# A change to a kernel

A Trainium2 kernel in raw Bass. Each change is traced through the code before it is run; then its result is given, and at the end why.

## The inputs

From the reference program:

~~~python
kernel_name = 'mk_gnn_ffn_d1_gnn_r32_1a6ee2'
~~~

The reference program's inputs, by name, type and shape:

~~~text
x: float32 [10000, 512]
src: int32 [5000]
dst: int32 [5000]
edge_weight: float32 [5000]
L0_gnn_w1: float32 [512, 512]
L0_gnn_w2: float32 [512, 512]
L0_gnn_w3: float32 [512, 512]
L0_gnn_b1: float32 [512]
L0_gnn_b2: float32 [512]
L0_gnn_b3: float32 [512]
L0_ffn_Wg: float32 [512, 8]
L0_ffn_W: float32 [8, 512, 64]
L0_ffn_V: float32 [8, 512, 64]
L0_ffn_W2: float32 [8, 64, 512]
~~~

## The kernel

This version passes the check below. Parts that the changes do not touch are left out, as marked.

~~~python
from contextlib import ExitStack
import concourse.bass as bass
from concourse import mybir
F32 = mybir.dt.float32
F32R = mybir.dt.float32r
I32 = mybir.dt.int32
U32 = mybir.dt.uint32
ALU = mybir.AluOpType
ACT = mybir.ActivationFunctionType
P = 128
LEAD = 9
EPS = 1e-5
EDGE_SLOTS = 4
class At:
    def __init__(self, turn, place, unroll):
        self.turn, self.place, self.unroll = turn, place, unroll
        self.n = turn * unroll + place
    def plus(self, k):
        turns, place = divmod(self.place + k, self.unroll)
        return At(self.turn + turns, place, self.unroll)
    def within(self, count):
        return not isinstance(self.n, int) or 0 <= self.n < count
    def beyond(self, count):
        return isinstance(self.n, int) and self.n >= count
    def is_first(self):
        return isinstance(self.n, int) and self.n == 0
def pair(n):
    return At(n // 2, n % 2, 2)
def four(n):
    return At(n // EDGE_SLOTS, n % EDGE_SLOTS, EDGE_SLOTS)
def after(eng, sem, count):
    if not isinstance(count, int) or count > 0:
        eng.wait_ge(sem, count)
def after_apart(eng, *waits):
    if isinstance(waits[0][1], int):
        for sem, count in waits:
            after(eng, sem, count)
        return
    counts = [eng.snap(count) for _, count in waits]
    for count in counts:
        eng.compute_val(count)
    eng.wait_ge(waits[0][0], 1)
    for (sem, _), count in zip(waits, counts):
        eng.wait_ge(sem, count)
def gnn_experts_kernel(nc, x, src_rows, src_cols, dst_cols, val_cols, w1, w2, w3, b1, b2, b3,
                       wg, wW, wV, wO, out):
    ROWS, D = x.shape
    TILES = ROWS // P
    C = D // P
    EDGE_TILES = src_cols.shape[1]
    NE = wg.shape[1]
    FE = D // NE
    SPARE = ROWS
    X_RING = LEAD + 4
    FILL_ROWS = 512
    FILLS = (ROWS + P) // FILL_ROWS
    assert D == 512 and ROWS % P == 0 and (TILES - LEAD) % 2 == 0 and LEAD % 2 == 1
    assert EDGE_TILES % EDGE_SLOTS == 0 and (ROWS + P) % FILL_ROWS == 0 and FILLS >= 2 * LEAD + 2
    agg = nc.dram_tensor("agg", (ROWS + P, D), F32, kind="Internal").ap()
    with ExitStack() as ctx:
        def sb(name, shape, dt=F32):
            return ctx.enter_context(nc.sbuf_tensor(name, shape, dt))
        def sem(name):
            return ctx.enter_context(nc.semaphore(name))
        ident = sb("ident", [P, P])
        before = sb("before", [P, P])
# ... lines 67 to 71 left out
        b2_all = sb("b2_all", [P, D])
        b3_all = sb("b3_all", [P, D])
        stage = [sb(f"stage{i}", [P, C, D]) for i in range(2)]
# ... lines 75 to 77 left out
        w2p, w3p, wWp, wVp = parts("w2"), parts("w3"), parts("wW"), parts("wV")
        wg_parts = sb("wg_parts", [P, C, 2 * NE], F32R)
        wg_raw = sb("wg_raw", [P, C, NE])
        weights = [(w3, w3p), (w2, w2p), (w1, w1O), (wW, wWp), (wV, wVp), (wO, w1O)]
        W3, W2, W1, WW, WV, WO = range(len(weights))
        x_ring = sb("x_ring", [P, X_RING, D])
        t_ring = sb("t_ring", [P, LEAD, D])
        g_ring = sb("g_ring", [P, LEAD, D])
        xn = sb("xn", [P, D])
        xnT = [(sb(f"xnT_hi{i}", [P, C, P], F32R), sb(f"xnT_lo{i}", [P, C, P], F32R)) for i in range(2)]
        a_st = sb("a_st", [P, 6])
        a_mv = sb("a_mv", [P, 2])
        a_rs = sb("a_rs", [P, 1])
        work = sb("work", [P, 10, D])
        edge_x = [work[:, i, :] for i in range(4)]
        edge_xn = work[:, 4, :]
        edge_msg = [work[:, 5 + i, :] for i in range(4)]
        b1_all = work[:, 9, :]
        agg_in = [work[:, i, :] for i in range(2)]
        diff, mixed, x1n, z_tanh, act, h = (work[:, 2 + i, :] for i in range(6))
        out_sb = [work[:, 8 + i, :] for i in range(2)]
        workr = [sb(f"workr{i}", [P, D], F32R) for i in range(4)]
        edge_hi, edge_lo = workr[0], workr[1]
        def chunked(a):
            return a[:, :].rearrange("p (c m) -> p c m", c=C)
        x1nT = (chunked(workr[0]), chunked(workr[1]))
        hT = (chunked(workr[2]), chunked(workr[3]))
        sumT = xnT
        same = [sb(f"same{i}", [P, P], F32R) for i in range(2)]
        same_before = sb("same_before", [P, P])
        src_row = [sb(f"src_row{i}", [P, P], I32) for i in range(4)]
        src_i = sb("src_i", [P, EDGE_TILES], I32)
        dst_i = sb("dst_i", [P, EDGE_TILES], I32)
        val = sb("val", [P, EDGE_TILES])
        src_f = sb("src_f", [P, EDGE_TILES])
        to_spare = sb("to_spare", [P, EDGE_TILES])
        target = sb("target", [P, EDGE_TILES], I32)
        dst_idx = [sb(f"dst_idx{i}", [P, 1], I32) for i in range(4)]
        src_idx = [sb(f"src_idx{i}", [P, 1], I32) for i in range(4)]
        earlier = sb("earlier", [P, 1])
# ... lines 118 to 122 left out
        b_st = sb("b_st", [P, 6])
        b_mv = sb("b_mv", [P, 2])
        b_rs = sb("b_rs", [P, 1])
        logit_parts_T = sb("logit_parts_T", [2 * NE, P])
        logit_parts = sb("logit_parts", [P, 2 * NE])
        logit = sb("logit", [P, NE])
        best = sb("best", [P, 8])
        best_i = sb("best_i", [P, 8], U32)
        best_f = sb("best_f", [P, 2])
        gap = sb("gap", [P, 1])
        e2 = sb("e2", [P, 1])
        total = sb("total", [P, 1])
        share = sb("share", [P, 2])
        gw1 = sb("gw1", [P, NE])
        gw2 = sb("gw2", [P, NE])
        gw = sb("gw", [P, NE])
        bank = [ctx.enter_context(nc.psum_tensor(f"bank{i}", [P, D], F32)) for i in range(8)]
        p_xnT_hT, p_x1nT, p_gate, p_trans, p_zw, p_zv, p_y, p_logit = bank
        p_sumT = [p_zw, p_zv]
        p_msg = [p_y, p_logit]
        p_logit_T = p_logit[0:2 * NE, 0:P]
        p_logit_rows = p_logit[:, P:P + 2 * NE]
        consts_ld = sem("consts_ld")
        edges_ld = sem("edges_ld")
        b1_ld = sem("b1_ld")
        filled = sem("filled")
        stage_ld = [sem(f"stage_ld{i}") for i in range(2)]
        wg_ld = sem("wg_ld")
        w_hi = sem("w_hi")
# ... lines 152 to 155 left out
        ident_rdy = sem("ident_rdy")
# ... lines 157 to 159 left out
        expert_rdy = sem("expert_rdy")
        src_f_rdy = sem("src_f_rdy")
        to_spare_rdy = sem("to_spare_rdy")
        x_ld = [sem(f"x_ld{i}") for i in range(2)]
        a_stats = sem("a_stats")
        a_moments = sem("a_moments")
        a_var = sem("a_var")
        a_rstd = sem("a_rstd")
        xn_rdy = sem("xn_rdy")
        xnT_ps = sem("xnT_ps")
        xnT_hi = sem("xnT_hi")
        xnT_lo = sem("xnT_lo")
        gate_ps = sem("gate_ps")
        trans_ps = sem("trans_ps")
        gate_sb = sem("gate_sb")
        gate_tanh = sem("gate_tanh")
        trans_sb = sem("trans_sb")
# ... lines 177 to 194 left out
        msg_ps = sem("msg_ps")
# ... lines 196 to 232 left out
        hT_ps = sem("hT_ps")
        hT_hi = sem("hT_hi")
        hT_lo = sem("hT_lo")
# ... lines 236 to 240 left out
        def _(sp):
            def load_weight(i):
                after(sp, w_lo, i - 1)
                sp.dma_start(stage[i % 2][:, :, :],
                             weights[i][0].rearrange("(c p) n -> p c n", p=P)).then_inc(stage_ld[i % 2], 16)
            def load_x(t):
                sp.dma_start(x_ring[:, t.n % X_RING, :], x[bass.ds(t.n * P, P), :]).then_inc(x_ld[t.place], 16)
            def fill(i):
                sp.dma_start(agg[i * FILL_ROWS:(i + 1) * FILL_ROWS, :].rearrange("(a p) d -> p a d", p=P),
                             b1_all.unsqueeze(1).to_broadcast([P, FILL_ROWS // P, D])).then_inc(filled, 16)
            def load_src_row(k):
                after(sp, same_rdy, k.n - EDGE_SLOTS + 1)
                sp.dma_start(src_row[k.place][:, :],
                             src_rows[bass.ds(k.n * P, P)].partition_broadcast(P)).then_inc(src_row_ld[k.place], 16)
            def load_agg(u):
                sp.dma_start(agg_in[u.place], agg[bass.ds(u.n * P, P), :]).then_inc(agg_ld[u.place], 16)
            load_x(pair(0))
            load_weight(W3)
            sp.dma_start(b1_all, b1.partition_broadcast(P)).then_inc(b1_ld, 16)
            load_weight(W2)
            load_x(pair(1))
            sp.dma_start(b3_all[:, :], b3.partition_broadcast(P)).then_inc(consts_ld, 16)
            sp.dma_start(b2_all[:, :], b2.partition_broadcast(P)).then_inc(consts_ld, 16)
            for edge_in, at in ((src_i, src_cols), (dst_i, dst_cols), (val, val_cols)):
                sp.dma_start(edge_in[:, :], at).then_inc(edges_ld, 16)
            sp.wait_ge(b1_ld, 16)
            fill(0)
            fill(1)
            for t in range(LEAD):
                after(sp, a_stats, t + 1)
                load_x(pair(t + 2))
                if t == 2:
                    load_weight(W1)
                if t == 3:
                    for k in range(EDGE_SLOTS):
                        load_src_row(four(k))
                for i in range(2 * t + 2, min(2 * t + 4, FILLS)):
                    fill(i)
            for i in range(2 * LEAD + 2, FILLS):
                fill(i)
            for k in range(EDGE_SLOTS, 2 * EDGE_SLOTS):
                load_src_row(four(k))
# ... lines 283 to 294 left out
            def rows(u):
                t = u.plus(LEAD)
                if u.plus(3).within(TILES):
                    after(sp, mixed_rdy, u.n + 2)
                    load_agg(u.plus(3))
                if t.plus(2).within(TILES):
                    after_apart(sp, (a_stats, t.n + 1), (out_rdy, u.n - 1))
                    load_x(t.plus(2))
                if u.plus(-1).within(TILES):
                    store_out(u.plus(-1))
            def store_out(v):
                after(sp, out_rdy, v.n + 1)
                sp.dma_start(out[bass.ds(v.n * P, P), :], out_sb[v.place]).then_inc(out_st[v.place], 16)
            rows(pair(0))
            rows(pair(1))
# ... lines 310 to 315 left out
            for place in range(2):
                sp.wait_ge(out_st[place], 16 * ((TILES + 1 - place) // 2))
        @block.gpsimd
        def _(pool):
            nc.gpsimd.memset(ident[:, :], 0.0).then_inc(memset_done, 1)
            nc.gpsimd.memset(before[:, :], 1.0).then_inc(memset_done, 1)
            nc.gpsimd.iota(expert_i[:, :], pattern=[[1, NE]], base=0, channel_multiplier=0).then_inc(iota_rdy, 1)
            nc.gpsimd.iota(spare_i[:, :], pattern=[[1, 1]], base=SPARE, channel_multiplier=1).then_inc(iota_rdy, 1)
            nc.gpsimd.memset(minus_half[:, :], -0.5).then_inc(memset_done, 1)
            pool.wait_ge(memset_done, 3)
            nc.gpsimd.affine_select(out=ident[:, :], in_=ident[:, :], compare_op=ALU.not_equal, fill=1.0,
                                    base=0, pattern=[[-1, P]], channel_multiplier=1).then_inc(ident_rdy, 1)
            nc.gpsimd.affine_select(out=before[:, :], in_=before[:, :], compare_op=ALU.is_gt, fill=0.0,
                                    base=0, pattern=[[-1, P]], channel_multiplier=1).then_inc(before_rdy, 1)
            def rstd(mv, rs, moments, n, var_rdy, done):
                after_apart(pool, (moments, n + 1))
                nc.gpsimd.tensor_scalar(rs[:, :], mv[:, 1:2], EPS, None, ALU.add).then_inc(var_rdy, 1)
                after(pool, var_rdy, n + 1)
                nc.gpsimd.tensor_tensor(rs[:, :], rs[:, :], minus_half[:, :], ALU.pow).then_inc(done, 1)
            def gather(k):
                after_apart(pool, (dst_idx_rdy, k.n + 1), (edge_xn_rdy, k.n - EDGE_SLOTS + 1))
                pool.indirect_dma_start(
                    out=edge_x[k.place], out_offset=None, in_=x,
                    in_offset=bass.IndirectOffsetOnAxis(ap=dst_idx[k.place][:, 0:1], axis=0),
                ).then_inc(gathered[k.place], 16)
            rstd(a_mv, a_rs, a_moments, 0, a_var, a_rstd)
            with pool.Fori(0, LEAD - EDGE_SLOTS) as t:
                rstd(a_mv, a_rs, a_moments, t + 1, a_var, a_rstd)
            for k in range(EDGE_SLOTS):
                gather(four(k))
                rstd(a_mv, a_rs, a_moments, LEAD - EDGE_SLOTS + k + 1, a_var, a_rstd)
            def edge_rstd(k):
                p = k.place % 2
                after(pool, e_var, k.n + 1)
                nc.gpsimd.tensor_tensor(e_rs[p][:, :], e_mv[p][:, 1:2], minus_half[:, :],
                                        ALU.pow).then_inc(e_rstd, 1)
            def edges(k):
                if k.plus(6).within(EDGE_TILES):
                    gather(k.plus(6))
                if k.plus(4).within(EDGE_TILES):
                    edge_rstd(k.plus(4))
                after_apart(pool, (src_idx_rdy, k.n + 1), (msg_sb, k.n + 1), (added, k.n * 16))
                pool.indirect_dma_start(
                    out=agg, out_offset=bass.IndirectOffsetOnAxis(ap=src_idx[k.place][:, 0:1], axis=0),
                    in_=edge_msg[k.place], in_offset=None, bounds_check=ROWS + P - 1, compute_op=ALU.add,
                ).then_inc(added, 16)
            for k in range(4):
                edge_rstd(four(k))
            for k in (4, 5):
                gather(four(k))
            pool.wait_ge(filled, 16 * FILLS)
            for k in range(EDGE_SLOTS):
                edges(four(k))
            with pool.Fori(1, EDGE_TILES // EDGE_SLOTS - 2) as q:
# ... lines 370 to 377 left out
            def rows(u):
                t = u.plus(LEAD)
                if t.beyond(TILES) and u.plus(2).within(TILES):
                    x1(u.plus(2))
                after(pool, hT_ps, u.n)
                after(pool, act_rdy, u.n + 1)
                after(pool, gw_rdy, u.n + 1)
                nc.gpsimd.tensor_tensor(
                    h.rearrange("p (e f) -> p e f", e=NE), act.rearrange("p (e f) -> p e f", e=NE),
                    gw[:, :].unsqueeze(2).to_broadcast([P, NE, FE]), ALU.mult).then_inc(h_rdy, 1)
                if t.within(TILES):
                    x1(u.plus(2))
                if t.plus(1).within(TILES):
                    rstd(a_mv, a_rs, a_moments, t.n + 1, a_var, a_rstd)
                if u.plus(2).within(TILES):
                    rstd(b_mv, b_rs, b_moments, u.n + 2, b_var, b_rstd)
            for u in range(2):
# ... lines 395 to 403 left out
        @block.scalar
        def _(act_e):
            def weight_hi(i):
                act_e.wait_ge(stage_ld[i % 2], 16 * (i // 2 + 1))
                nc.scalar.activation(weights[i][1][0][:, :, :], stage[i % 2][:, :, :], ACT.Copy).then_inc(w_hi, 1)
            def xnT_high(t):
                after(act_e, trans_ps, t.n - 1)
                after(act_e, xnT_ps, t.n + 1)
                nc.scalar.activation(xnT[t.place][0][:, :, :], chunked(p_xnT_hT), ACT.Copy).then_inc(xnT_hi, 1)
            def gate_act(t):
                after(act_e, gate_sb, t.n + 1)
                ring = g_ring[:, t.n % LEAD, :]
                nc.scalar.activation(ring, ring, ACT.Tanh, scale=0.5).then_inc(gate_tanh, 1)
            def gather_index(k):
                after(act_e, gathered[k.place], 16 * k.turn)
                nc.scalar.activation(dst_idx[k.place][:, :], dst_i[:, bass.ds(k.n, 1)],
                                     ACT.Copy).then_inc(dst_idx_rdy, 1)
            weight_hi(W3)
            xnT_high(pair(0))
            weight_hi(W2)
            def ahead(t):
                xnT_high(t.plus(1))
                gate_act(t)
            ahead(pair(0))
            ahead(pair(1))
# ... lines 429 to 452 left out
            def edges(k):
                if k.plus(1).within(EDGE_TILES):
                    sumT_high(k.plus(1))
                if k.plus(2).within(EDGE_TILES):
                    edge_high(k.plus(2))
                if k.plus(6).within(EDGE_TILES):
                    gather_index(k.plus(6))
                if k.within(EDGE_TILES):
                    message(k)
# ... lines 462 to 465 left out
                    edges(At(q, place, EDGE_SLOTS))
            for k in range(EDGE_TILES - 2 * EDGE_SLOTS, EDGE_TILES):
                edges(four(k))
            xnT_high(pair(LEAD))
            weight_hi(WW)
            weight_hi(WV)
            act_e.wait_ge(wg_ld, 16)
            nc.scalar.activation(wg_parts[:, :, 0:NE], wg_raw[:, :, :], ACT.Copy).then_inc(wg_hi, 1)
            def x1nT_high(u):
                after(act_e, x1nT_ps, u.n + 1)
                nc.scalar.activation(x1nT[0], chunked(p_x1nT), ACT.Copy).then_inc(x1nT_hi, 1)
            def second_share(u):
                after(act_e, gap_rdy, u.n + 1)
                nc.scalar.activation(e2[:, :], gap[:, :], ACT.Exp).then_inc(e2_rdy, 1)
            def hT_high(v):
                after(act_e, hT_ps, v.n + 1)
                nc.scalar.activation(hT[0], chunked(p_xnT_hT), ACT.Copy).then_inc(hT_hi, 1)
            def rows(u):
                t = u.plus(LEAD)
                if u.plus(-1).within(TILES):
                    hT_high(u.plus(-1))
                after(act_e, logit_T_ps, u.n + 1)
                nc.scalar.activation(logit_parts_T[:, :], p_logit_T, ACT.Copy).then_inc(logit_T_sb, 1)
                after(act_e, silu_rdy, u.n)
                after(act_e, zw_ps, u.n + 1)
                nc.scalar.activation(z_tanh, p_zw[:, :], ACT.Tanh, scale=0.5).then_inc(z_tanh_rdy, 1)
                if t.beyond(TILES):
                    second_share(u)
                if t.within(TILES) and not u.is_first():
                    xnT_high(t)
                if u.plus(1).within(TILES):
                    x1nT_high(u.plus(1))
                if t.within(TILES):
                    second_share(u)
                if t.within(TILES):
                    gate_act(t)
# ... lines 502 to 512 left out
        def _(dve):
            def f32(a):
                return a.bitcast(F32)
            def low_part(out, whole, high, have_high, count, done):
                after(dve, have_high, count)
                nc.vector.tensor_tensor(out, whole, f32(high), ALU.subtract).then_inc(done, 1)
            def weight_lo(i):
                hi, lo = weights[i][1]
                low_part(lo[:, :, :], stage[i % 2][:, :, :], hi[:, :, :], w_hi, i + 1, w_lo)
            def a_moments_of(t):
                after(dve, x_ld[t.place], 16 * (t.turn + 1))
                nc.vector.bn_stats(a_st[:, :], x_ring[:, t.n % X_RING, :]).then_inc(a_stats, 1)
                after_apart(dve, (a_stats, t.n + 1))
                nc.vector.bn_aggr(a_mv[:, :], a_st[:, :]).then_inc(a_moments, 1)
            def a_norm(t):
                after(dve, a_rstd, t.n + 1)
                nc.vector.tensor_scalar(xn[:, :], x_ring[:, t.n % X_RING, :], a_mv[:, 0:1], a_rs[:, :],
                                        ALU.subtract, ALU.mult).then_inc(xn_rdy, 1)
            def xnT_low(t):
                hi, lo = xnT[t.place]
                low_part(lo[:, :, :], chunked(p_xnT_hT), hi[:, :, :], xnT_hi, t.n + 1, xnT_lo)
            def gate_bias(t):
                after(dve, gate_ps, t.n + 1)
                nc.vector.tensor_tensor(g_ring[:, t.n % LEAD, :], p_gate[:, :], b3_all[:, :],
                                        ALU.add).then_inc(gate_sb, 1)
            def trans_bias(t):
                after(dve, trans_ps, t.n + 1)
                nc.vector.tensor_tensor(t_ring[:, t.n % LEAD, :], p_trans[:, :], b2_all[:, :],
                                        ALU.add).then_inc(trans_sb, 1)
            a_moments_of(pair(0))
            a_norm(pair(0))
            weight_lo(W3)
            xnT_low(pair(0))
            weight_lo(W2)
            dve.wait_ge(consts_ld, 32)
            def ahead(t):
                a_moments_of(t.plus(1))
                a_norm(t.plus(1))
                gate_bias(t)
                if not (isinstance(t.n, int) and t.n == LEAD - 1):
                    xnT_low(t.plus(1))
                trans_bias(t)
            with dve.Fori(0, LEAD // 2) as i:
                ahead(At(i, 0, 2))
                ahead(At(i, 1, 2))
            dve.wait_ge(iota_rdy, 2)
# ... lines 559 to 613 left out
            def edges(k):
                k1, k2, k4 = k.plus(1), k.plus(2), k.plus(4)
                has2, has4 = k2.within(EDGE_TILES), k4.within(EDGE_TILES)
                if has2:
                    e_scale_of(k2)
                    same_target(k2)
                    e_norm(k2)
                    count_earlier(k2)
                if has4:
                    e_stats_of(k4)
                if k1.within(EDGE_TILES):
                    sumT_low(k1)
                if has2:
                    target_shift(k2)
                    edge_low(k2)
                if has4:
                    e_moments_of(k4)
                if has2:
                    target_of(k2)
                if has4:
                    e_variance(k4)
            for k in range(2):
                e_stats_of(four(k))
                e_moments_of(four(k))
                e_variance(four(k))
            a_moments_of(pair(LEAD))
            a_norm(pair(LEAD))
            gate_bias(pair(LEAD - 1))
            edges(four(-2))
            trans_bias(pair(LEAD - 1))
            for k in range(-1, EDGE_SLOTS):
# ... lines 645 to 647 left out
                    edges(At(q, place, EDGE_SLOTS))
            for k in range(EDGE_TILES - EDGE_SLOTS, EDGE_TILES):
                edges(four(k))
            xnT_low(pair(LEAD))
            weight_lo(WW)
            weight_lo(WV)
            low_part(wg_parts[:, :, NE:], wg_raw[:, :, :], wg_parts[:, :, 0:NE], wg_hi, 1, wg_lo)
# ... lines 655 to 676 left out
            def x1nT_low(u):
                low_part(x1nT[1], chunked(p_x1nT), x1nT[0], x1nT_hi, u.n + 1, x1nT_lo)
            def hT_low(v):
                low_part(hT[1], chunked(p_xnT_hT), hT[0], hT_hi, v.n + 1, hT_lo)
            def activate(u):
                after(dve, h_rdy, u.n)
                after(dve, z_tanh_rdy, u.n + 1)
                nc.vector.scalar_tensor_tensor(act, z_tanh, 1.0, p_zw[:, :], ALU.add,
                                               ALU.mult).then_inc(silu_rdy, 1)
# ... lines 686 to 723 left out
            def rows(u):
                t = u.plus(LEAD)
                if not u.is_first():
                    xnT_low(t)
                activate(u)
                multiply(u)
                logits(u)
                x1nT_low(u.plus(1))
                shares(u)
                if not u.is_first():
                    residual(u.plus(-1))
                mix(u.plus(2))
                if t.plus(1).within(TILES):
                    a_moments_of(t.plus(1))
                gate_bias(t)
                if t.plus(1).within(TILES):
                    a_norm(t.plus(1))
                b_moments_of(u.plus(2))
                trans_bias(t)
                hT_low(u)
                b_norm(u.plus(2))
# ... lines 745 to 778 left out
        def _(pe):
            def product(ps, lhsT, rhs):
                terms = [(lhsT[a], rhs[b], c) for c in range(C) for a, b in ((0, 0), (0, 1), (1, 0))]
                for n, (a, b, c) in enumerate(terms):
                    last = nc.tensor.matmul(ps, a[:, c, :], b[:, c, :], start=n == 0, stop=n == len(terms) - 1)
                return last
            def transposed(ps, rows):
                for c in range(C):
                    last = nc.tensor.transpose(ps[:, c * P:(c + 1) * P], rows[:, c * P:(c + 1) * P], ident[:, :])
                return last
            def xn_transpose(t, v):
                if v is not None:
                    after(pe, hT_lo, v.n + 1)
                after(pe, xn_rdy, t.n + 1)
                transposed(p_xnT_hT, xn).then_inc(xnT_ps, 1)
            def gate_product(t):
                after(pe, gate_sb, t.n)
                after(pe, xnT_lo, t.n + 1)
                product(p_gate[:, :], xnT[t.place], w3p).then_inc(gate_ps, 1)
            def trans_product(t):
                after(pe, trans_sb, t.n)
                product(p_trans[:, :], xnT[t.place], w2p).then_inc(trans_ps, 1)
            pe.wait_ge(ident_rdy, 1)
            xn_transpose(pair(0), None)
            pe.wait_ge(w_lo, W3 + 1)
            def ahead(t):
                gate_product(t)
                if not (isinstance(t.n, int) and t.n == LEAD - 1):
                    xn_transpose(t.plus(1), None)
                trans_product(t)
            gate_product(pair(0))
            xn_transpose(pair(1), None)
            pe.wait_ge(w_lo, W2 + 1)
            trans_product(pair(0))
            ahead(pair(1))
# ... lines 814 to 831 left out
            def edges(k):
                if k.plus(1).within(EDGE_TILES):
                    sums(k.plus(1))
                if k.within(EDGE_TILES):
                    messages(k)
# ... lines 837 to 845 left out
            def x1n_transpose(u):
                after(pe, x1n_rdy, u.n + 1)
                transposed(p_x1nT, x1n).then_inc(x1nT_ps, 1)
# ... lines 849 to 851 left out
            def experts_in(u):
# ... lines 853 to 862 left out
                else:
                    logit_transpose(u)
                    product(p_zv[:, :], x1nT, wVp).then_inc(zv_ps, 1)
            def h_transpose(u):
                after(pe, h_rdy, u.n + 1)
                transposed(p_xnT_hT, h).then_inc(hT_ps, 1)
            def experts_out(v):
                after(pe, out_rdy, v.n)
                if v.plus(LEAD + 1).beyond(TILES):
                    after(pe, hT_lo, v.n + 1)
                product(p_y[:, :], hT, w1O).then_inc(y_ps, 1)
            def rows(u):
                t = u.plus(LEAD)
                experts_in(u)
                if t.within(TILES) and not u.is_first():
                    xn_transpose(t, u.plus(-1))
                if u.plus(1).within(TILES):
                    x1n_transpose(u.plus(1))
                if u.plus(-1).within(TILES):
                    experts_out(u.plus(-1))
                if t.within(TILES) and not u.is_first():
                    gate_product(t)
                    trans_product(t)
                h_transpose(u)
            xn_transpose(pair(LEAD), None)
            gate_product(pair(LEAD))
            trans_product(pair(LEAD))
            x1n_transpose(pair(0))
            pe.wait_ge(wg_lo, 1)
            pe.wait_ge(w_lo, WV + 1)
            rows(pair(0))
            pe.wait_ge(w_lo, WO + 1)
# ... lines 895 to 901 left out
def kernel(x, src, dst, edge_weight, L0_gnn_w1, L0_gnn_w2, L0_gnn_w3, L0_gnn_b1, L0_gnn_b2, L0_gnn_b3,
# ... lines 903 to 907 left out
    padded = -(-rows // P) * P
# ... lines 909 to 912 left out
    xp = np.zeros((padded, d), x.dtype)
    xp[:rows] = x
    srcp = np.full(edges, padded - 1, src.dtype)
    srcp[:len(src)] = src
    dstp = np.zeros(edges, dst.dtype)
    dstp[:len(dst)] = dst
    valp = np.zeros(edges, edge_weight.dtype)
    valp[:len(edge_weight)] = edge_weight
    def columns(a):
        return np.ascontiguousarray(np.asarray(a).reshape(-1, P).T)
    def experts_side_by_side(w):
        return np.ascontiguousarray(np.transpose(np.asarray(w), (1, 0, 2)).reshape(d, -1))
    arrays = {
        "x": xp, "src_rows": srcp, "src_cols": columns(srcp), "dst_cols": columns(dstp),
        "val_cols": columns(valp), "w1": L0_gnn_w1, "w2": L0_gnn_w2, "w3": L0_gnn_w3,
        "b1": L0_gnn_b1, "b2": L0_gnn_b2, "b3": L0_gnn_b3, "wg": L0_ffn_Wg,
        "wW": experts_side_by_side(L0_ffn_W), "wV": experts_side_by_side(L0_ffn_V),
# ... lines 930 to 933 left out
    ins = {k: nc.dram_tensor("in_" + k, v.shape, mybir.dt.from_np(v.dtype), kind="ExternalInput").ap()
           for k, v in arrays.items()}
    out = nc.dram_tensor("out_rows", (padded, d), F32, kind="ExternalOutput").ap()
# ... lines 937 to 940 left out
~~~

## The check

Each version is built for the chip and then run in the instruction-level simulator with its race detector on. The run must end, and the outputs must be finite and agree with the reference within bounds. A version can fail by a data race, a semaphore race, a deadlock, NaN or inf, wrong values, a read of memory that it has not written, or a refusal by the build. The simulator fills memory that was never written with NaN and refuses most reads of bytes that still belong to an earlier tile. The race detector takes semaphore waits and drains, with what follows from them, as order. Queue order serves between TensorE's matmuls and transposes, except in the row-tile case below; on another engine it does not order a compute instruction's write after an earlier compute instruction's read, whatever the distance. It also counts as data races, when nothing orders them, two engines on one PSUM bank and 32-partition quadrant, reads included; two matmuls from different row tiles of one tiling mode into one bank and quadrant; and two Pool instructions in which different Q7 cores both read or both write the same 16 partitions, the cores being counted from each operand's start partition. A wait on an engine's compute instruction covers its earlier compute instructions. Most reads of SBUF or PSUM bytes last written under another tensor's name are refused, padding included.

## Change 1, to the kernel above

~~~diff
--- before.py
+++ after.py
@@ -42,7 +42,7 @@
     eng.wait_ge(waits[0][0], 1)
     for (sem, _), count in zip(waits, counts):
         eng.wait_ge(sem, count)
-def gnn_experts_kernel(nc, x, src_rows, src_cols, dst_cols, val_cols, w1, w2, w3, b1, b2, b3,
+def gnn_experts_kernel(nc, x, xT, src_rows, src_cols, dst_cols, val_cols, w1, w2, w3, b1, b2, b3,
                        wg, wW, wV, wO, out):
     ROWS, D = x.shape
     TILES = ROWS // P
@@ -80,19 +80,21 @@
         wg_raw = sb("wg_raw", [P, C, NE])
         weights = [(w3, w3p), (w2, w2p), (w1, w1O), (wW, wWp), (wV, wVp), (wO, w1O)]
         W3, W2, W1, WW, WV, WO = range(len(weights))
+        CENTRED = 2
         x_ring = sb("x_ring", [P, X_RING, D])
         t_ring = sb("t_ring", [P, LEAD, D])
         g_ring = sb("g_ring", [P, LEAD, D])
-        xn = sb("xn", [P, D])
-        xnT = [(sb(f"xnT_hi{i}", [P, C, P], F32R), sb(f"xnT_lo{i}", [P, C, P], F32R)) for i in range(2)]
+        xT_in = [sb(f"xT_in{i}", [P, C, P]) for i in range(2)]
+        xT_parts = [(sb(f"xT_hi{i}", [P, C, P], F32R), sb(f"xT_lo{i}", [P, C, P], F32R)) for i in range(2)]
         a_st = sb("a_st", [P, 6])
         a_mv = sb("a_mv", [P, 2])
-        a_rs = sb("a_rs", [P, 1])
+        a_rs = [sb(f"a_rs{i}", [P, 1]) for i in range(2)]
         work = sb("work", [P, 10, D])
         edge_x = [work[:, i, :] for i in range(4)]
         edge_xn = work[:, 4, :]
         edge_msg = [work[:, 5 + i, :] for i in range(4)]
         b1_all = work[:, 9, :]
+        pair_sum, chunk_sum, one_over_D = work[:, 4:6, :], work[:, 6, :], work[:, 7, 0:P]
         agg_in = [work[:, i, :] for i in range(2)]
         diff, mixed, x1n, z_tanh, act, h = (work[:, 2 + i, :] for i in range(6))
         out_sb = [work[:, 8 + i, :] for i in range(2)]
@@ -102,8 +104,8 @@
             return a[:, :].rearrange("p (c m) -> p c m", c=C)
         x1nT = (chunked(workr[0]), chunked(workr[1]))
         hT = (chunked(workr[2]), chunked(workr[3]))
-        sumT = xnT
-        same = [sb(f"same{i}", [P, P], F32R) for i in range(2)]
+        sumT = xT_parts
+        same = [workr[2][:, i * P:(i + 1) * P] for i in range(2)]
         same_before = sb("same_before", [P, P])
         src_row = [sb(f"src_row{i}", [P, P], I32) for i in range(4)]
         src_i = sb("src_i", [P, EDGE_TILES], I32)
@@ -111,7 +113,7 @@
         val = sb("val", [P, EDGE_TILES])
         src_f = sb("src_f", [P, EDGE_TILES])
         to_spare = sb("to_spare", [P, EDGE_TILES])
-        target = sb("target", [P, EDGE_TILES], I32)
+        target = src_i
         dst_idx = [sb(f"dst_idx{i}", [P, 1], I32) for i in range(4)]
         src_idx = [sb(f"src_idx{i}", [P, 1], I32) for i in range(4)]
         earlier = sb("earlier", [P, 1])
@@ -123,8 +125,8 @@
         b_st = sb("b_st", [P, 6])
         b_mv = sb("b_mv", [P, 2])
         b_rs = sb("b_rs", [P, 1])
-        logit_parts_T = sb("logit_parts_T", [2 * NE, P])
-        logit_parts = sb("logit_parts", [P, 2 * NE])
+        logit_parts_T = same_before[0:2 * NE, :]
+        logit_parts, gw1, gw2, gw = (val[:, i * NE:j * NE] for i, j in ((0, 2), (2, 3), (3, 4), (4, 5)))
         logit = sb("logit", [P, NE])
         best = sb("best", [P, 8])
         best_i = sb("best_i", [P, 8], U32)
@@ -133,14 +135,12 @@
         e2 = sb("e2", [P, 1])
         total = sb("total", [P, 1])
         share = sb("share", [P, 2])
-        gw1 = sb("gw1", [P, NE])
-        gw2 = sb("gw2", [P, NE])
-        gw = sb("gw", [P, NE])
         bank = [ctx.enter_context(nc.psum_tensor(f"bank{i}", [P, D], F32)) for i in range(8)]
-        p_xnT_hT, p_x1nT, p_gate, p_trans, p_zw, p_zv, p_y, p_logit = bank
+        p_hT, p_x1nT, p_gate, p_trans, p_zw, p_zv, p_y, p_logit = bank
         p_sumT = [p_zw, p_zv]
         p_msg = [p_y, p_logit]
         p_logit_T = p_logit[0:2 * NE, 0:P]
+        p_mean = [p_gate, p_trans]
         p_logit_rows = p_logit[:, P:P + 2 * NE]
         consts_ld = sem("consts_ld")
         edges_ld = sem("edges_ld")
@@ -160,15 +160,18 @@
         expert_rdy = sem("expert_rdy")
         src_f_rdy = sem("src_f_rdy")
         to_spare_rdy = sem("to_spare_rdy")
+        w_sum = sem("w_sum")
+        w_pairs = sem("w_pairs")
+        w_mean = sem("w_mean")
+        w_centred = sem("w_centred")
         x_ld = [sem(f"x_ld{i}") for i in range(2)]
+        xT_ld = [sem(f"xT_ld{i}") for i in range(2)]
         a_stats = sem("a_stats")
         a_moments = sem("a_moments")
         a_var = sem("a_var")
         a_rstd = sem("a_rstd")
-        xn_rdy = sem("xn_rdy")
-        xnT_ps = sem("xnT_ps")
-        xnT_hi = sem("xnT_hi")
-        xnT_lo = sem("xnT_lo")
+        xT_hi = sem("xT_hi")
+        xT_lo = sem("xT_lo")
         gate_ps = sem("gate_ps")
         trans_ps = sem("trans_ps")
         gate_sb = sem("gate_sb")
@@ -245,7 +248,12 @@
                              weights[i][0].rearrange("(c p) n -> p c n", p=P)).then_inc(stage_ld[i % 2], 16)
             def load_x(t):
                 sp.dma_start(x_ring[:, t.n % X_RING, :], x[bass.ds(t.n * P, P), :]).then_inc(x_ld[t.place], 16)
+            def load_xT(t):
+                after(sp, xT_lo, t.n - 1)
+                sp.dma_start(xT_in[t.place][:, :, :], xT[bass.ds(t.n * P, P), :].rearrange("p (c r) -> p c r", c=C)
+                             ).then_inc(xT_ld[t.place], 16)
             def fill(i):
+                after(sp, filled, 16 * (i - 1))
                 sp.dma_start(agg[i * FILL_ROWS:(i + 1) * FILL_ROWS, :].rearrange("(a p) d -> p a d", p=P),
                              b1_all.unsqueeze(1).to_broadcast([P, FILL_ROWS // P, D])).then_inc(filled, 16)
             def load_src_row(k):
@@ -254,11 +262,13 @@
                              src_rows[bass.ds(k.n * P, P)].partition_broadcast(P)).then_inc(src_row_ld[k.place], 16)
             def load_agg(u):
                 sp.dma_start(agg_in[u.place], agg[bass.ds(u.n * P, P), :]).then_inc(agg_ld[u.place], 16)
+            load_weight(W3)
             load_x(pair(0))
-            load_weight(W3)
+            load_xT(pair(0))
             sp.dma_start(b1_all, b1.partition_broadcast(P)).then_inc(b1_ld, 16)
             load_weight(W2)
             load_x(pair(1))
+            load_xT(pair(1))
             sp.dma_start(b3_all[:, :], b3.partition_broadcast(P)).then_inc(consts_ld, 16)
             sp.dma_start(b2_all[:, :], b2.partition_broadcast(P)).then_inc(consts_ld, 16)
             for edge_in, at in ((src_i, src_cols), (dst_i, dst_cols), (val, val_cols)):
@@ -269,14 +279,14 @@
             for t in range(LEAD):
                 after(sp, a_stats, t + 1)
                 load_x(pair(t + 2))
+                load_xT(pair(t + 2))
                 if t == 2:
                     load_weight(W1)
                 if t == 3:
                     for k in range(EDGE_SLOTS):
                         load_src_row(four(k))
-                for i in range(2 * t + 2, min(2 * t + 4, FILLS)):
-                    fill(i)
-            for i in range(2 * LEAD + 2, FILLS):
+                fill(t + 2)
+            for i in range(LEAD + 2, FILLS):
                 fill(i)
             for k in range(EDGE_SLOTS, 2 * EDGE_SLOTS):
                 load_src_row(four(k))
@@ -300,6 +310,7 @@
                 if t.plus(2).within(TILES):
                     after_apart(sp, (a_stats, t.n + 1), (out_rdy, u.n - 1))
                     load_x(t.plus(2))
+                    load_xT(t.plus(2))
                 if u.plus(-1).within(TILES):
                     store_out(u.plus(-1))
             def store_out(v):
@@ -317,12 +328,13 @@
                 sp.wait_ge(out_st[place], 16 * ((TILES + 1 - place) // 2))
         @block.gpsimd
         def _(pool):
+            nc.gpsimd.memset(one_over_D, 1.0 / D).then_inc(memset_done, 1)
             nc.gpsimd.memset(ident[:, :], 0.0).then_inc(memset_done, 1)
             nc.gpsimd.memset(before[:, :], 1.0).then_inc(memset_done, 1)
             nc.gpsimd.iota(expert_i[:, :], pattern=[[1, NE]], base=0, channel_multiplier=0).then_inc(iota_rdy, 1)
             nc.gpsimd.iota(spare_i[:, :], pattern=[[1, 1]], base=SPARE, channel_multiplier=1).then_inc(iota_rdy, 1)
             nc.gpsimd.memset(minus_half[:, :], -0.5).then_inc(memset_done, 1)
-            pool.wait_ge(memset_done, 3)
+            pool.wait_ge(memset_done, 4)
             nc.gpsimd.affine_select(out=ident[:, :], in_=ident[:, :], compare_op=ALU.not_equal, fill=1.0,
                                     base=0, pattern=[[-1, P]], channel_multiplier=1).then_inc(ident_rdy, 1)
             nc.gpsimd.affine_select(out=before[:, :], in_=before[:, :], compare_op=ALU.is_gt, fill=0.0,
@@ -338,12 +350,15 @@
                     out=edge_x[k.place], out_offset=None, in_=x,
                     in_offset=bass.IndirectOffsetOnAxis(ap=dst_idx[k.place][:, 0:1], axis=0),
                 ).then_inc(gathered[k.place], 16)
-            rstd(a_mv, a_rs, a_moments, 0, a_var, a_rstd)
-            with pool.Fori(0, LEAD - EDGE_SLOTS) as t:
-                rstd(a_mv, a_rs, a_moments, t + 1, a_var, a_rstd)
+            def a_rstd_of(t):
+                rstd(a_mv, a_rs[t.place], a_moments, t.n, a_var, a_rstd)
+            a_rstd_of(pair(0))
+            a_rstd_of(pair(1))
             for k in range(EDGE_SLOTS):
                 gather(four(k))
-                rstd(a_mv, a_rs, a_moments, LEAD - EDGE_SLOTS + k + 1, a_var, a_rstd)
+                a_rstd_of(pair(k + 2))
+            for t in range(EDGE_SLOTS + 2, LEAD + 1):
+                a_rstd_of(pair(t))
             def edge_rstd(k):
                 p = k.place % 2
                 after(pool, e_var, k.n + 1)
@@ -354,6 +369,8 @@
                     gather(k.plus(6))
                 if k.plus(4).within(EDGE_TILES):
                     edge_rstd(k.plus(4))
+                if k.is_first():
+                    pool.wait_ge(filled, 16 * FILLS)
                 after_apart(pool, (src_idx_rdy, k.n + 1), (msg_sb, k.n + 1), (added, k.n * 16))
                 pool.indirect_dma_start(
                     out=agg, out_offset=bass.IndirectOffsetOnAxis(ap=src_idx[k.place][:, 0:1], axis=0),
@@ -363,7 +380,6 @@
                 edge_rstd(four(k))
             for k in (4, 5):
                 gather(four(k))
-            pool.wait_ge(filled, 16 * FILLS)
             for k in range(EDGE_SLOTS):
                 edges(four(k))
             with pool.Fori(1, EDGE_TILES // EDGE_SLOTS - 2) as q:
@@ -388,7 +404,7 @@
                 if t.within(TILES):
                     x1(u.plus(2))
                 if t.plus(1).within(TILES):
-                    rstd(a_mv, a_rs, a_moments, t.n + 1, a_var, a_rstd)
+                    a_rstd_of(t.plus(1))
                 if u.plus(2).within(TILES):
                     rstd(b_mv, b_rs, b_moments, u.n + 2, b_var, b_rstd)
             for u in range(2):
@@ -404,12 +420,16 @@
         @block.scalar
         def _(act_e):
             def weight_hi(i):
-                act_e.wait_ge(stage_ld[i % 2], 16 * (i // 2 + 1))
+                if i < CENTRED:
+                    act_e.wait_ge(w_centred, i + 1)
+                else:
+                    act_e.wait_ge(stage_ld[i % 2], 16 * (i // 2 + 1))
                 nc.scalar.activation(weights[i][1][0][:, :, :], stage[i % 2][:, :, :], ACT.Copy).then_inc(w_hi, 1)
-            def xnT_high(t):
+            def xT_high(t):
                 after(act_e, trans_ps, t.n - 1)
-                after(act_e, xnT_ps, t.n + 1)
-                nc.scalar.activation(xnT[t.place][0][:, :, :], chunked(p_xnT_hT), ACT.Copy).then_inc(xnT_hi, 1)
+                after(act_e, xT_ld[t.place], 16 * (t.turn + 1))
+                nc.scalar.activation(xT_parts[t.place][0][:, :, :], xT_in[t.place][:, :, :],
+                                     ACT.Copy).then_inc(xT_hi, 1)
             def gate_act(t):
                 after(act_e, gate_sb, t.n + 1)
                 ring = g_ring[:, t.n % LEAD, :]
@@ -418,11 +438,11 @@
                 after(act_e, gathered[k.place], 16 * k.turn)
                 nc.scalar.activation(dst_idx[k.place][:, :], dst_i[:, bass.ds(k.n, 1)],
                                      ACT.Copy).then_inc(dst_idx_rdy, 1)
+            xT_high(pair(0))
             weight_hi(W3)
-            xnT_high(pair(0))
             weight_hi(W2)
             def ahead(t):
-                xnT_high(t.plus(1))
+                xT_high(t.plus(1))
                 gate_act(t)
             ahead(pair(0))
             ahead(pair(1))
@@ -466,7 +486,8 @@
                     edges(At(q, place, EDGE_SLOTS))
             for k in range(EDGE_TILES - 2 * EDGE_SLOTS, EDGE_TILES):
                 edges(four(k))
-            xnT_high(pair(LEAD))
+            act_e.wait_ge(msg_ps, EDGE_TILES)
+            xT_high(pair(LEAD))
             weight_hi(WW)
             weight_hi(WV)
             act_e.wait_ge(wg_ld, 16)
@@ -479,7 +500,7 @@
                 nc.scalar.activation(e2[:, :], gap[:, :], ACT.Exp).then_inc(e2_rdy, 1)
             def hT_high(v):
                 after(act_e, hT_ps, v.n + 1)
-                nc.scalar.activation(hT[0], chunked(p_xnT_hT), ACT.Copy).then_inc(hT_hi, 1)
+                nc.scalar.activation(hT[0], chunked(p_hT), ACT.Copy).then_inc(hT_hi, 1)
             def rows(u):
                 t = u.plus(LEAD)
                 if u.plus(-1).within(TILES):
@@ -492,7 +513,7 @@
                 if t.beyond(TILES):
                     second_share(u)
                 if t.within(TILES) and not u.is_first():
-                    xnT_high(t)
+                    xT_high(t)
                 if u.plus(1).within(TILES):
                     x1nT_high(u.plus(1))
                 if t.within(TILES):
@@ -524,35 +545,50 @@
                 nc.vector.bn_stats(a_st[:, :], x_ring[:, t.n % X_RING, :]).then_inc(a_stats, 1)
                 after_apart(dve, (a_stats, t.n + 1))
                 nc.vector.bn_aggr(a_mv[:, :], a_st[:, :]).then_inc(a_moments, 1)
-            def a_norm(t):
-                after(dve, a_rstd, t.n + 1)
-                nc.vector.tensor_scalar(xn[:, :], x_ring[:, t.n % X_RING, :], a_mv[:, 0:1], a_rs[:, :],
-                                        ALU.subtract, ALU.mult).then_inc(xn_rdy, 1)
-            def xnT_low(t):
-                hi, lo = xnT[t.place]
-                low_part(lo[:, :, :], chunked(p_xnT_hT), hi[:, :, :], xnT_hi, t.n + 1, xnT_lo)
+            def xT_low(t):
+                hi, lo = xT_parts[t.place]
+                low_part(lo[:, :, :], xT_in[t.place][:, :, :], hi[:, :, :], xT_hi, t.n + 1, xT_lo)
             def gate_bias(t):
                 after(dve, gate_ps, t.n + 1)
-                nc.vector.tensor_tensor(g_ring[:, t.n % LEAD, :], p_gate[:, :], b3_all[:, :],
-                                        ALU.add).then_inc(gate_sb, 1)
+                after(dve, a_rstd, t.n + 1)
+                nc.vector.scalar_tensor_tensor(g_ring[:, t.n % LEAD, :], p_gate[:, :], a_rs[t.place][:, :],
+                                               b3_all[:, :], ALU.mult, ALU.add).then_inc(gate_sb, 1)
             def trans_bias(t):
                 after(dve, trans_ps, t.n + 1)
-                nc.vector.tensor_tensor(t_ring[:, t.n % LEAD, :], p_trans[:, :], b2_all[:, :],
-                                        ALU.add).then_inc(trans_sb, 1)
+                nc.vector.scalar_tensor_tensor(t_ring[:, t.n % LEAD, :], p_trans[:, :], a_rs[t.place][:, :],
+                                               b2_all[:, :], ALU.mult, ALU.add).then_inc(trans_sb, 1)
+            def chunks_added(i):
+                dve.wait_ge(stage_ld[i], 16)
+                w = stage[i]
+                nc.vector.tensor_tensor(pair_sum, w[:, 0:2, :], w[:, 2:4, :], ALU.add).then_inc(w_pairs, 1)
+                dve.wait_ge(w_pairs, i + 1)
+                after(dve, w_mean, i)
+                nc.vector.tensor_tensor(chunk_sum, pair_sum[:, 0, :], pair_sum[:, 1, :], ALU.add).then_inc(w_sum, 1)
+            def centred(i):
+                dve.wait_ge(w_mean, i + 1)
+                nc.vector.tensor_tensor(stage[i][:, :, :], stage[i][:, :, :],
+                                        p_mean[i][:, :].unsqueeze(1).to_broadcast([P, C, D]),
+                                        ALU.subtract).then_inc(w_centred, 1)
+            chunks_added(W3)
+            centred(W3)
             a_moments_of(pair(0))
-            a_norm(pair(0))
+            chunks_added(W2)
             weight_lo(W3)
-            xnT_low(pair(0))
+            xT_low(pair(0))
+            centred(W2)
+            a_moments_of(pair(1))
             weight_lo(W2)
             dve.wait_ge(consts_ld, 32)
             def ahead(t):
+                xT_low(t.plus(1))
+                gate_bias(t)
                 a_moments_of(t.plus(1))
-                a_norm(t.plus(1))
-                gate_bias(t)
-                if not (isinstance(t.n, int) and t.n == LEAD - 1):
-                    xnT_low(t.plus(1))
                 trans_bias(t)
-            with dve.Fori(0, LEAD // 2) as i:
+            xT_low(pair(1))
+            gate_bias(pair(0))
+            trans_bias(pair(0))
+            ahead(pair(1))
+            with dve.Fori(1, LEAD // 2) as i:
                 ahead(At(i, 0, 2))
                 ahead(At(i, 1, 2))
             dve.wait_ge(iota_rdy, 2)
@@ -636,9 +672,8 @@
                 e_stats_of(four(k))
                 e_moments_of(four(k))
                 e_variance(four(k))
+            gate_bias(pair(LEAD - 1))
             a_moments_of(pair(LEAD))
-            a_norm(pair(LEAD))
-            gate_bias(pair(LEAD - 1))
             edges(four(-2))
             trans_bias(pair(LEAD - 1))
             for k in range(-1, EDGE_SLOTS):
@@ -648,7 +683,7 @@
                     edges(At(q, place, EDGE_SLOTS))
             for k in range(EDGE_TILES - EDGE_SLOTS, EDGE_TILES):
                 edges(four(k))
-            xnT_low(pair(LEAD))
+            xT_low(pair(LEAD))
             weight_lo(WW)
             weight_lo(WV)
             low_part(wg_parts[:, :, NE:], wg_raw[:, :, :], wg_parts[:, :, 0:NE], wg_hi, 1, wg_lo)
@@ -677,7 +712,7 @@
             def x1nT_low(u):
                 low_part(x1nT[1], chunked(p_x1nT), x1nT[0], x1nT_hi, u.n + 1, x1nT_lo)
             def hT_low(v):
-                low_part(hT[1], chunked(p_xnT_hT), hT[0], hT_hi, v.n + 1, hT_lo)
+                low_part(hT[1], chunked(p_hT), hT[0], hT_hi, v.n + 1, hT_lo)
             def activate(u):
                 after(dve, h_rdy, u.n)
                 after(dve, z_tanh_rdy, u.n + 1)
@@ -724,7 +759,7 @@
             def rows(u):
                 t = u.plus(LEAD)
                 if not u.is_first():
-                    xnT_low(t)
+                    xT_low(t)
                 activate(u)
                 multiply(u)
                 logits(u)
@@ -733,11 +768,9 @@
                 if not u.is_first():
                     residual(u.plus(-1))
                 mix(u.plus(2))
+                gate_bias(t)
                 if t.plus(1).within(TILES):
                     a_moments_of(t.plus(1))
-                gate_bias(t)
-                if t.plus(1).within(TILES):
-                    a_norm(t.plus(1))
                 b_moments_of(u.plus(2))
                 trans_bias(t)
                 hT_low(u)
@@ -786,28 +819,24 @@
                 for c in range(C):
                     last = nc.tensor.transpose(ps[:, c * P:(c + 1) * P], rows[:, c * P:(c + 1) * P], ident[:, :])
                 return last
-            def xn_transpose(t, v):
-                if v is not None:
-                    after(pe, hT_lo, v.n + 1)
-                after(pe, xn_rdy, t.n + 1)
-                transposed(p_xnT_hT, xn).then_inc(xnT_ps, 1)
             def gate_product(t):
                 after(pe, gate_sb, t.n)
-                after(pe, xnT_lo, t.n + 1)
-                product(p_gate[:, :], xnT[t.place], w3p).then_inc(gate_ps, 1)
+                after(pe, xT_lo, t.n + 1)
+                product(p_gate[:, :], xT_parts[t.place], w3p).then_inc(gate_ps, 1)
             def trans_product(t):
                 after(pe, trans_sb, t.n)
-                product(p_trans[:, :], xnT[t.place], w2p).then_inc(trans_ps, 1)
-            pe.wait_ge(ident_rdy, 1)
-            xn_transpose(pair(0), None)
+                product(p_trans[:, :], xT_parts[t.place], w2p).then_inc(trans_ps, 1)
+            def column_means(i):
+                pe.wait_ge(w_sum, i + 1)
+                nc.tensor.matmul(p_mean[i][:, :], one_over_D, chunk_sum, start=True, stop=True).then_inc(w_mean, 1)
+            pe.wait_ge(memset_done, 4)
+            column_means(W3)
+            column_means(W2)
             pe.wait_ge(w_lo, W3 + 1)
             def ahead(t):
                 gate_product(t)
-                if not (isinstance(t.n, int) and t.n == LEAD - 1):
-                    xn_transpose(t.plus(1), None)
                 trans_product(t)
             gate_product(pair(0))
-            xn_transpose(pair(1), None)
             pe.wait_ge(w_lo, W2 + 1)
             trans_product(pair(0))
             ahead(pair(1))
@@ -865,17 +894,14 @@
                     product(p_zv[:, :], x1nT, wVp).then_inc(zv_ps, 1)
             def h_transpose(u):
                 after(pe, h_rdy, u.n + 1)
-                transposed(p_xnT_hT, h).then_inc(hT_ps, 1)
+                transposed(p_hT, h).then_inc(hT_ps, 1)
             def experts_out(v):
                 after(pe, out_rdy, v.n)
-                if v.plus(LEAD + 1).beyond(TILES):
-                    after(pe, hT_lo, v.n + 1)
+                after(pe, hT_lo, v.n + 1)
                 product(p_y[:, :], hT, w1O).then_inc(y_ps, 1)
             def rows(u):
                 t = u.plus(LEAD)
                 experts_in(u)
-                if t.within(TILES) and not u.is_first():
-                    xn_transpose(t, u.plus(-1))
                 if u.plus(1).within(TILES):
                     x1n_transpose(u.plus(1))
                 if u.plus(-1).within(TILES):
@@ -884,9 +910,9 @@
                     gate_product(t)
                     trans_product(t)
                 h_transpose(u)
-            xn_transpose(pair(LEAD), None)
             gate_product(pair(LEAD))
             trans_product(pair(LEAD))
+            pe.wait_ge(ident_rdy, 1)
             x1n_transpose(pair(0))
             pe.wait_ge(wg_lo, 1)
             pe.wait_ge(w_lo, WV + 1)
@@ -920,10 +946,13 @@
     valp[:len(edge_weight)] = edge_weight
     def columns(a):
         return np.ascontiguousarray(np.asarray(a).reshape(-1, P).T)
+    def transposed_tiles(a):
+        a = a.reshape(-1, P, d // P, P)
+        return np.ascontiguousarray(np.transpose(a, (0, 3, 2, 1))).reshape(padded, d)
     def experts_side_by_side(w):
         return np.ascontiguousarray(np.transpose(np.asarray(w), (1, 0, 2)).reshape(d, -1))
     arrays = {
-        "x": xp, "src_rows": srcp, "src_cols": columns(srcp), "dst_cols": columns(dstp),
+        "x": xp, "xT": transposed_tiles(xp), "src_rows": srcp, "src_cols": columns(srcp), "dst_cols": columns(dstp),
         "val_cols": columns(valp), "w1": L0_gnn_w1, "w2": L0_gnn_w2, "w3": L0_gnn_w3,
         "b1": L0_gnn_b1, "b2": L0_gnn_b2, "b3": L0_gnn_b3, "wg": L0_ffn_Wg,
         "wW": experts_side_by_side(L0_ffn_W), "wV": experts_side_by_side(L0_ffn_V),
~~~

### Trace

1. The hunks, in order.
- Signature: adds `xT`.
- SBUF: `xn` and `xnT` go. `xT_in` and `xT_parts` arrive. `a_rs` becomes two buffers, while `a_mv` stays single. `pair_sum`, `chunk_sum` and `one_over_D` alias `work` rows 4 to 7.
- Aliases: `same` on `workr[2]`, `target` on `src_i`, `logit_parts_T` on `same_before`, the gate weights on `val`.
- PSUM: `p_mean` aliases `p_gate` and `p_trans`; `p_hT` is the renamed bank.
- Semaphores: `w_sum`, `w_pairs`, `w_mean`, `w_centred`, `xT_ld`, `xT_hi`, `xT_lo` added; `xn_rdy` and the `xnT_*` ones removed.
- SP: `load_xT` added, fills throttled to one per trip.
- Pool: one more memset, `memset_done` now 4, `a_rstd_of`, the `filled` wait moved into `edges`.
- ScalarE: `xT_high`, `weight_hi` on `w_centred`, a wait on `msg_ps`.
- VectorE: `a_norm` removed, the scale folded into the biases, weights centred, order changed.
- PE: `column_means` added, transposes of xn removed, `hT_lo` wait unconditional.
- Host: `transposed_tiles`.

2. Algebra. Subtracting each column's mean over D from w2 and w3 gives (x - mean)·w = x·w_centred, and rstd is a per-row factor applied before the bias. `chunk_sum` adds the four row chunks, and the matmul with 1/512 over 128 partitions puts the column mean in every output row. The host layout puts x[t, r, c*P+p] at row t*P+p, column c*P+r, which is what `"p (c r) -> p c r"` reads. Values agree.

3. Legality of the new operands. `column_means` is fp32, with K=128 and N=512: one 2 KiB bank. `centred` has one PSUM input and one SBUF input. `scalar_tensor_tensor` has one PSUM tensor, a [P,1] SBUF scalar and an SBUF tensor, all starting at partition 0. The Trainium skill limits a VectorE instruction to one tensor input from PSUM ("PSUM — Partial Sum Buffer"), and this is kept. `xT_in` adds 4096 bytes per partition; `xn` and `same` return 3072 and `logit_parts_T` 512, with `target` on top. Growth is small and no total can be formed.

4. Startup of the centring. `chunks_added(W3)` waits `stage_ld[0]` at 16 and writes `pair_sum`; `w_pairs` reaches 1, then `chunk_sum` raises `w_sum` to 1. PE waits `memset_done` 4 and `w_sum` 1, writes `p_gate`, and `w_mean` becomes 1. `centred(W3)` waits for that and raises `w_centred` to 1. For W2, could `pair_sum` be overwritten during the first chunk sum? `w_mean` 1 already followed `w_sum` 1, so no. `after(dve, w_mean, i)` also guards `chunk_sum` against PE's read. `gate_product(0)` overwrites `p_gate` only after `xT_lo` 1, behind `centred(W3)` on the same engine. `trans_product(0)` waits for `w_lo` 2, behind `centred(W2)`. Both banks are guarded.

5. Is there a cycle at the start? ScalarE runs `xT_high(0)` on `xT_ld[0]`, then `weight_hi(W3)` on `w_centred` 1, then `weight_hi(W2)` on `w_centred` 2. VectorE needs `w_hi` 1 and `xT_hi` 1 before `centred(W2)`, and both come before ScalarE's wait for 2. There is no cycle.

6. `xT_in` reuse. `load_xT(t+2)` waits `xT_lo` >= t+1, meaning `xT_low(t)` is done, which itself waited for `xT_hi` t+1. At t=0 the load of tile 2 waits for 1; at t=8 tile 10 waits for 9, supplied by `xT_low(8)` in `ahead(7)`. Both readers are covered. `xT_high(t)` waits `trans_ps` t-1, so PE's last `gate_product` and `trans_product` on that slot have finished.

7. `a_rs` reuse. Pool writes `a_rs[0]` for tile 2 after `a_moments` 3. That bn_aggr sits in `ahead(1)`, behind `trans_bias(0)`, and a wait covers earlier VectorE instructions. In `ahead(4)`, `a_moments_of(5)` follows `trans_bias(3)`, the last reader of `a_rs[1]`. In rows, `a_moments_of(t+1)` follows `trans_bias(t-1)`. The two scale buffers hold.

8. The removed `a_norm` carried `after(dve, a_rstd, t.n + 1)`. That wait also protected the single `a_mv`: Pool reads `mv[:, 1:2]` in `rstd`, and the next bn_aggr overwrites it. Does every later `a_moments_of(t+1)` still follow a wait for `a_rstd` t+1? In `ahead(1)`, `gate_bias(1)` waits for 2 before `a_moments_of(2)`. In `ahead(7)`, `gate_bias(7)` waits for 8 before tile 8. At the edge phase `gate_bias(8)` waits for 9 before `a_moments_of(9)`. In rows `gate_bias(t)` now stands ahead of `a_moments_of(t+1)`. These are sound.

9. The remaining pair is tiles 0 and 1, in the prologue: `a_moments_of(pair(0))`, `chunks_added(W2)`, `weight_lo(W3)`, `xT_low(pair(0))`, `centred(W2)`, `a_moments_of(pair(1))`. The first `gate_bias(pair(0))`, with its wait for `a_rstd` 1, comes only after that. Could another wait between them carry Pool's read?
- `stage_ld[1]` 16: an SP load with no wait on Pool.
- `w_pairs` 2 and `a_stats` 2: VectorE's own.
- `w_mean` 1 and 2: PE, which waits for `memset_done` 4 and `w_sum`. The memsets precede `rstd` on Pool and say nothing of it.
- `w_hi` 1 and `xT_hi` 1: ScalarE, behind `w_centred`, `xT_ld`.
- `x_ld[1]` 16: `load_x(pair(1))`, issued by SP with no wait before it.
None follows `a_var` or `a_rstd`.

10. On Pool, `a_rstd_of(pair(0))` waits `a_moments` 1 and then issues `tensor_scalar(rs, mv[:, 1:2], EPS, ...)`. That read of `a_mv` is ordered after bn_aggr 0 but not before bn_aggr 1, which writes `a_mv[:, :]`. Both sides are printed in full, with no omitted line between them. The engines run independently, so the read and the write are unordered: a data race, even where the read usually happens much earlier. Tile 1's read is safe, since bn_aggr 2 waits for `a_rstd` 2.

11. Remaining places. The moved `filled` wait still precedes the first scatter. `fill(i)` waits 16(i-1), leaving two fills in flight at most. `hT_lo` before `experts_out(v)` comes from `hT_low(v)`, fed by ScalarE's `hT_high(v)` at the start of rows(v+1); PE's `h_transpose(v)` precedes both. For `same`, `target`, `same_before` and `val` some readers and writers (`same_target`, `target_of`, `logits`, `count_earlier`, `sums`) are left out, so nothing is concluded there.

12. Weighing. Build legality, deadlock and values show no fault in the printed lines. The one finding is `a_mv` at tiles 0 and 1: the wait removed with `a_norm` is replaced everywhere except in the prologue. It is met very early and is unordered on every schedule, so the race detector should be expected to report a data race on `a_mv` between Pool's `tensor_scalar` and VectorE's second `bn_aggr`.

Verdict before the run: it fails with a data race (chance of passing: 9 in 100).

### Result

The version failed with a semaphore race.

~~~text
SemaphoreRace: SP (I-72) waits for semaphore $103 filled >= 16, which can be met by SP (I-65) (incremented it to 16) and also by SP (I-66) (incremented it to 32): on hardware the wait may pass after either.
~~~

## Trying a fix

SP's wait for `filled >= 16` is the one in `fill(2)`, from the added `after(sp, filled, 16 * (i - 1))`. By then `fill(0)` and `fill(1)` are both issued, since their own counts are not positive. Both DMAs add 16 to `filled`, nothing orders one before the other, and either can meet the wait. Every later `fill(i)` repeats this. A repair must count every increment already issued: `16 * i` does, leaving one fill in flight. Two semaphores would keep two in flight, but need more edits. The first scatter's wait for `16 * FILLS` is already complete. Step 9's separate gap is mended too: `after(dve, a_rstd, 1)` before `a_moments_of(pair(1))` orders Pool's read of `a_mv` before the second `bn_aggr`.

~~~diff
--- before.py
+++ after.py
@@ -254,5 +254,5 @@
                              ).then_inc(xT_ld[t.place], 16)
             def fill(i):
-                after(sp, filled, 16 * (i - 1))
+                after(sp, filled, 16 * i)
                 sp.dma_start(agg[i * FILL_ROWS:(i + 1) * FILL_ROWS, :].rearrange("(a p) d -> p a d", p=P),
                              b1_all.unsqueeze(1).to_broadcast([P, FILL_ROWS // P, D])).then_inc(filled, 16)
@@ -577,4 +577,5 @@
             xT_low(pair(0))
             centred(W2)
+            after(dve, a_rstd, 1)
             a_moments_of(pair(1))
             weight_lo(W2)
~~~

Each `fill(i)` now waits for exactly the increments issued before it, so the next one is ordered after that wait. SP waits only on its own DMAs there, so no cycle arises. Pool's first `a_rstd_of` needs only `a_moments` 1, raised before VectorE's new wait. No space or semaphore is added. The remaining risk is the reuse of `val`, `src_i`, `workr[2]` and `same_before`, whose users are partly left out. Chance of passing: 77 in 100.

The patched version passed the check.

The run confirms that both patched places pass together; it proves neither alone and was not on a chip. `16 * i` cures the fault with more order than needed: the overlap of two fills is given up. That a repair "must count every increment already issued" is too strict: an increment that the wait does not count is also safe when it is ordered after the increments that the wait counted. The forecast's "needs only `a_moments` 1" is false: Pool's queue also waits for `memset_done` 4. The gate weights take `val` columns up to `5 * NE`, and no printed line asserts `EDGE_TILES >= 5 * NE`.

## Why change 1 failed

"DMA: Bandwidth & Descriptors" in the Trainium skill gives the rule: a DMA's engines add to the semaphore separately, so two in flight on one semaphore can meet a wait before either has landed. Before the change, the only printed wait on it was Pool's total.

On a chip the early pass would only loosen the throttle: fills write disjoint `agg` rows, only read `b1_all`, and the scatter waits for the total.

The trace in hindsight. Step 11 went wrong. It says "`fill(i)` waits 16(i-1), leaving two fills in flight at most", which assumes that a count of 16 means that one whole fill has finished. No step asked which increments could make up the 16, and the bound of two is false: partial counts can let `fill(2)` start with both still running.

Step 12 then called `a_mv` the one finding. The race in steps 9 and 10 follows from the printed code, but the first result does not show it, and no run tested it alone. The patched version no longer has it: `after(dve, a_rstd, 1)` before `a_moments_of(pair(1))` follows Pool's read of `mv[:, 1:2]`.

To carry over. When a change adds a wait for an intermediate count on a semaphore, list every DMA that can be in flight on it. Check that each increment that the wait does not count is ordered after the wait, or after the increments that it counts. Do this even where the wait is only a throttle.
